# A change to a kernel

A Trainium2 kernel in Tile for eight cores. Each change is traced through the code before it is run; then its result is given, and at the end why.

## The inputs

From the reference program:

~~~python
kernel_name = 'mk_macaron_d1_jaxref_r8_60d043'
_drawn_inputs = setup_float32
def setup_float32(seed: int=0):
    np.random.seed(seed)
    _w = jnp.asarray
    def _L0_attn_setup():
        import jax, jax.numpy as jnp
        import numpy as np
        B, N, DIM = (2, 256, 256)
        HEADS, DIM_HEAD, GQA = (16, 64, 4)
        KV_HEADS = HEADS // GQA
        DIM_INNER = HEADS * DIM_HEAD
        KV_INNER = KV_HEADS * DIM_HEAD
        THETA = 10000.0
        def _rotate_half(t):
            t1, t2 = jnp.split(t, 2, axis=-1)
            return jnp.concatenate([-t2, t1], axis=-1)
        key = jax.random.key(0)
        k1, k2, k3 = jax.random.split(key, 3)
        x = jax.random.normal(k1, (B, N, DIM), dtype=jnp.float32)
        gamma = jnp.ones((DIM,), dtype=jnp.float32)
        w_qkv = jax.random.normal(k2, (DIM, DIM_INNER + 2 * KV_INNER), dtype=jnp.float32) * DIM ** (-0.5)
        w_out = jax.random.normal(k3, (DIM_INNER, DIM), dtype=jnp.float32) * DIM_INNER ** (-0.5)
        return {'x': x, 'gamma': gamma, 'w_qkv': w_qkv, 'w_out': w_out}
    _L0_attn_in = _L0_attn_setup()
    def _L0_ffn_setup():
        import jax, jax.numpy as jnp
        import numpy as np
        DIM_IN = 256
        DIM_HIDDEN = 1024
        key = jax.random.key(0)
        k_x, k_g, k_u, k_d = jax.random.split(key, 4)
        s_in = 1.0 / np.sqrt(DIM_IN)
        s_hid = 1.0 / np.sqrt(DIM_HIDDEN)
        x = jax.random.normal(k_x, (4, 256, DIM_IN), dtype=jnp.float32)
        w_gate = jax.random.uniform(k_g, (DIM_HIDDEN, DIM_IN), jnp.float32, -s_in, s_in)
        w_up = jax.random.uniform(k_u, (DIM_HIDDEN, DIM_IN), jnp.float32, -s_in, s_in)
        w_down = jax.random.uniform(k_d, (DIM_IN, DIM_HIDDEN), jnp.float32, -s_hid, s_hid)
        return {'x': x, 'w_gate': w_gate, 'w_up': w_up, 'w_down': w_down}
    _L0_ffn_in = _L0_ffn_setup()
    _d = {'L0_attn_x': _L0_attn_in['x'], 'L0_attn_gamma': _L0_attn_in['gamma'], 'L0_attn_w_qkv': _L0_attn_in['w_qkv'], 'L0_attn_w_out': _L0_attn_in['w_out'], 'L0_ffn_w_gate': _L0_ffn_in['w_gate'], 'L0_ffn_w_up': _L0_ffn_in['w_up'], 'L0_ffn_w_down': _L0_ffn_in['w_down']}
    _x0 = _d['L0_attn_x']
    _d['L0_attn_x'] = jax.random.normal(jax.random.fold_in(jax.random.key(0), 1), (8, 256, 256), dtype=_x0.dtype)
    del _x0
    return _d
def setup_float32(seed=0):
    import zlib
    import numpy as np
    out = dict(_drawn_inputs(seed))
    spreads = {'L0_attn_gamma': (1.0, 0.2)}
    factors = {}
    for name, (base, spread) in spreads.items():
        noise = np.random.default_rng([zlib.crc32(name.encode()), seed]).standard_normal(out[name].shape)
        drawn = base * np.exp(spread * noise) if base else spread * noise
        out[name] = jnp.asarray(drawn.astype(out[name].dtype))
    for name, factor in factors.items():
        out[name] = (out[name] * factor).astype(out[name].dtype)
    return out
def setup_inputs():
    return {k: jnp.asarray(v).astype(jnp.bfloat16) for k, v in setup_float32(0).items()}
~~~

## The kernel

This version passes the check below.

~~~python
import itertools
import ml_dtypes
import numpy as np
from concourse import mybir
from concourse.libnrt import (
    PhysicalAddress,
    get_dma_mask_from_physical,
    logical_to_physical_core_id,
)
from concourse.masks import make_identity
BF = mybir.dt.bfloat16
F32 = mybir.dt.float32
ALU = mybir.AluOpType
ACT = mybir.ActivationFunctionType
ORDER = (
    "warm.PE.0 fill.PE bn10.V ra1.PE.1 ra0.PE.2 bn11.V Tu.PE.3 fill.PE ag10.V fill.PE ag11.V "
    "ve10.V fill.PE eTu.V fill.PE pw10.P Twg0a.PE.4 ve11.V pw11.P Twg0b.PE bu.P xn10.V T10.PE.5 "
    "ewg0.V Td.PE.6 eT10.A Twg1a.PE.7 eTd.A Twg1b.PE xn11.V gf00.PE.3 ewg1.V T11.PE.5 bd.P "
    "uf00.PE.4 sgf00.A gf01.PE.6 eT11.A hf00.V uf01.PE.0 sgf01.A gf10.PE.7 hf01.V dn10a.PE "
    "sgf10.A uf10.PE.3 dn10b.PE hf10.V wrk.A gf11.PE.5 bn20.V uf11.PE.4 sgf11.A ag20.V xg20.V "
    "pw20.P dn11a.PE tbE.A hf11.V rf20.P T20.PE.6 rh20.P eT20.V rb20.PE.0 dn11b.PE cs0.V x10.A "
    "k0.PE.7 bn21.V q00.PE.3 ag21.V ek0.A xg21.V pw21.P rp0.PE.5 v0.PE.4 eq00.A t20.V T21.PE.6 "
    "rf21.P q01.PE.0 rh21.P t10.V eT21.A qc00.P qs00.V x11.A rb21.PE.2 k1.PE.7 eq01.A kc0.V "
    "ks0.V q11.PE.3 cs1.V ev0.A qs01.V ek1.A S000.PE.61 qc01.V eq11.A t21.V q10.PE.0 x000.A "
    "t11.V qs11.V S010.PE.24 x010.A m00.P ks1.V kc1.V eq10.A v1.PE.7 qc11.V m01.P av00.PE.3 "
    "x020.A S111.PE.61 qc10.V qs10.P x030.A rc00.V ev1.V S110.PE.02 on00.V x131.A av01.PE.4 "
    "m03.V m02.P x130.A ot00.PE.7 S100.PE.31 rc01.V eo00.V x120.A m13.P on01.V av02.PE.2 x100.A "
    "av03.PE.7 pj00.PE rc02.V rc03.V S101.PE.40 on02.V x121.A on03.V x110.A ot01.PE.3 m12.P "
    "ot03.PE.2 x101.A ot02.PE.6 eo01.V av13.PE.7 eo03.V av12.PE.1 x111.A eo02.V m10.P rc13.V "
    "pj03.PE rc12.V tbS.A pj01.PE on13.V pj02.PE m11.P on12.V av10.PE.3 bn30.V ot12.PE.4 "
    "av11.PE.2 rc10.V ag30.V ot13.PE.6 on10.V x20.A rp1.PE.0 eo13.A ve30.V rc11.V ot10.PE.7 "
    "xm30.V pw30.P eo12.A pj13.PE on11.V eo10.A T30.PE.1 flag1.V rb30.PE.5 ot11.PE.3 et30.A "
    "pj10.PE eo11.V flagm.PE.6 pj12.PE eT30.V pj11.PE flag2.V gs00.PE.4 bn31.V gs01.PE.2 ag31.V "
    "x21.A ve31.V sgs00.A pw31.P xm31.V us00.PE.7 sgs01.A us01.PE.1 hs00.V T31.PE.3 rb31.PE.5 "
    "hs01.V et31.A dn30a.PE.6 eT31.V dn30b.PE yo0.V "
)
TAIL = (
    "gs10.PE.0 us10.PE.4 sgs10.A gs11.PE.2 hs10.V ubs11.PE.7 sgs11.A uas11.PE.3 dn31p.PE.1 "
    "has11.V hbs11.V dn31q.PE dn31r.PE yo1.V "
)
def input_shard_spec():
    eight = ("core_a", "core_b", "hbm")
    return {
        "L0_attn_x": (eight, None, None),
        "L0_ffn_w_up": (eight, None),
        "L0_ffn_w_down": (None, eight),
    }
def _consts():
    inv = 10000.0 ** (-(np.arange(0, 64, 2, dtype=np.float32) / 64))
    fr = inv[np.arange(128) % 32][:, None] * np.arange(256, dtype=np.float32)[None, :]
    mask = (np.arange(128)[:, None] <= np.arange(128)[None, :]).astype(np.float32)
    return np.concatenate([np.cos(fr), np.sin(fr), mask], axis=1).astype(ml_dtypes.bfloat16)
def kernel(tc, ins, outs):
    nc = tc.nc
    x_d = ins["L0_attn_x"]
    out = outs[0]
    cst_d = nc.inline_tensor(_consts(), name="rope_consts")
    S2 = range(2)
    with (
        tc.sbuf_pool(name="w", bufs=1) as wp,
        tc.psum_pool(name="ps", bufs=1) as pp,
    ):
        def sb(shape, name, dt=BF):
            return wp.tile(shape, dt, name=name)
        def sb2(shape, name, dt=BF):
            return [sb(shape, f"{name}{s}", dt) for s in S2]
        banks = []
        turn = itertools.cycle(range(8))
        def bank(shape, name, dt=F32):
            k = banks.pop(0) if banks else next(turn)
            return pp.tile(shape, dt, name=name, tag=f"b{k}", bufs=1)
        xin = sb([128, 2, 256], "xin")
        wg = sb([128, 8, 256], "wg")
        wu = sb([128, 256], "wu")
        wd = sb([128, 2, 128], "wd")
        uT = sb([128, 2, 128], "uT")
        dT = sb([128, 256], "dT")
        wqkv = sb([128, 2, 1536], "wqkv")
        wo = sb([128, 8, 256], "wo")
        cst = sb([128, 640], "cst")
        gam = sb([128, 256], "gam")
        wgT = sb([128, 2, 1024], "wgT")
        wuT = sb([128, 8, 256], "wuT")
        wdT = sb([128, 8, 256], "wdT")
        wrk = sb([128, 2, 4, 64], "wrk")
        ident = sb([128, 128], "ident")
        ident2 = sb([128, 128], "ident2")
        mhalf = sb([128, 1], "mhalf", F32)
        V = sb([128, 2, 4, 65], "V")
        warm = sb([128, 512], "warm")
        trig2 = cst[:, 0:512].rearrange("p (k t) -> p k t", k=2)
        mask = cst[:, 512:640]
        RMAX = (4 * 1e-5 / 2.56e26) ** -0.5
        wg_d = ins["L0_ffn_w_gate"][:, :].rearrange("(t p) d -> p t d", p=128)
        wo_d = ins["L0_attn_w_out"][:, :].rearrange("(i s kv d) c -> s i d kv c", i=2, s=2, kv=4, d=64)
        gam_d = ins["L0_attn_gamma"][:].unsqueeze(0).to_broadcast([128, 256])
        wqkv_d = ins["L0_attn_w_qkv"][:, :].rearrange("(c p) h -> p c h", p=128)
        nc.sync.dma_start(out=xin[:], in_=x_d[0].rearrange("(s p) d -> p s d", p=128))
        nc.scalar.dma_start(out=wu[:], in_=ins["L0_ffn_w_up"][:, :])
        nc.sync.dma_start(out=wg[:, 0:4, :], in_=wg_d[:, 0:4, :])
        nc.sync.dma_start(out=wg[:, 4:8, :], in_=wg_d[:, 4:8, :])
        nc.sync.dma_start(
            out=wd[:], in_=ins["L0_ffn_w_down"][:, :].rearrange("(c p) h -> p c h", p=128)
        )
        nc.sync.dma_start(out=gam[:], in_=gam_d)
        nc.scalar.preload_act_table(ACT.Silu)
        def later_loads(after):
            loads = [
                nc.sync.dma_start(out=wqkv[:, :, 1024:1536], in_=wqkv_d[:, :, 1024:1536]),
                nc.sync.dma_start(out=cst[:], in_=cst_d[:, :]),
                nc.sync.dma_start(out=wqkv[:, :, 0:1024], in_=wqkv_d[:, :, 0:1024]),
            ]
            for s in S2:
                for i in S2:
                    loads.append(nc.sync.dma_start(
                        out=wo[s * 64 : s * 64 + 64, :, :].rearrange("d (kv i) c -> i d kv c", i=2)[i],
                        in_=wo_d[s, i],
                    ))
            for ld in loads:
                tc.add_manual_dep(
                    ld.ins, after.ins.name,
                    mybir.DependencyInfo(mybir.DependencyClass.Sync, mybir.DependencyReason.DATA),
                    reason="behind the broadcasts")
        NEAR, FAR = range(1, 4), range(4, 8)
        gat = [[sb([128, len(g), 256], f"gat{s}{k}") for k, g in enumerate((NEAR, FAR))] for s in S2]
        landing = [wuT[:], wdT[:]] + [g[:] for p in gat for g in p]
        yo = sb2([128, 256], "yo")
        x1 = sb2([128, 256], "x1")
        x2 = sb2([128, 256], "x2", F32)
        xT1 = sb2([128, 2, 128], "xT1")
        xT2 = sb2([128, 2, 128], "xT2")
        xT3 = sb2([128, 2, 128], "xT3")
        xTc = sb2([128, 2, 128], "xTc")
        rw = sb2([128, 1], "rw", F32)
        rh = {f"{n}{s}": sb([128, 1], f"rh{n}{s}") for n in "23" for s in S2}
        csr = sb2([128, 2, 128], "csr")
        h1 = sb2([128, 8, 128], "h1")
        h2 = sb2([128, 8, 128], "h2")
        qb = sb2([128, 8, 128], "qb")
        kb = sb2([128, 4, 128], "kb")
        qc = sb2([128, 8, 128], "qc")
        qs = sb2([128, 8, 128], "qs")
        kc = sb2([128, 2, 128], "kc")
        ks = sb2([128, 2, 128], "ks")
        t1 = sb2([128, 4, 128], "t1")
        t2 = sb2([128, 4, 128], "t2")
        oT = sb2([128, 8, 128], "oT")
        stt = {f"{n}{s}": sb([128, 6], f"st{n}{s}", F32) for n in "123" for s in S2}
        mvt = {f"{n}{s}": sb([128, 2], f"mv{n}{s}", F32) for n in "123" for s in S2}
        vet = {f"{n}{s}": sb([128, 1], f"ve{n}{s}", F32) for n in "123" for s in S2}
        rst = {f"{n}{s}": sb([128, 1], f"rs{n}{s}", F32) for n in "123" for s in S2}
        xnt = {f"{n}{s}": sb([128, 256], f"xn{n}{s}") for n in "123" for s in S2}
        B = {}
        Pt = {}
        on = {}
        rcall = sb([128, 2, 16], "rcall", F32)
        def copy(e, dst, src):
            return (nc.vector.tensor_copy if e == "V" else nc.scalar.copy)(dst, src)
        def mul(o, a, b, e="V"):
            (nc.gpsimd if e == "P" else nc.vector).tensor_tensor(out=o, in0=a, in1=b, op=ALU.mult)
        def trig(t, s, n):
            return csr[s][:, t, :].unsqueeze(1).to_broadcast([128, n, 128])
        STEP = {}
        SPLIT = ("s11",)
        def step(name, fn):
            STEP[name] = fn
        def f_warm(e):
            B["warm"] = w = bank([128, 512], "warmps")
            for _ in range(4):
                nc.tensor.matmul(w[:], lhsT=warm[:, 0:128], rhs=warm[:], start=True, stop=True)
        step("warm", f_warm)
        step("fill", lambda e: nc.tensor.matmul(
            B["warm"][:, 0:128], lhsT=warm[:, 0:128], rhs=warm[:, 0:128], start=True, stop=True))
        def mk_share(k, src, own, every, sem):
            def tr(e):
                B["T" + k] = tp = bank([128, 256], "T" + k, BF)
                for c in S2:
                    nc.tensor.transpose(tp[:, c * 128 : c * 128 + 128], src[c], ident[:])
            def ev(e):
                i = copy(e, own, B["T" + k][:])
                if k == "d":
                    later_loads(i)
            def send(e):
                inc = cc.remote_dma_broadcast_einops(
                    every[:], own, remote_sem=cc.sems[sem], repeat="R p f -> S p R f")
                cc.wait_inc(cc.sems[sem], inc, acquire=[every[:]])
            step("T" + k, tr)
            step("eT" + k, ev)
            step("b" + k, send)
        mk_share("u", [wu[:, 0:128], wu[:, 128:256]], uT[:].rearrange("p c q -> p (c q)"), wuT, 4)
        mk_share("d", [wd[:, 0, :], wd[:, 1, :]], dT[:], wdT, 5)
        def ln_src(n, s):
            return xin[:, s, :] if n == "1" else B[f"y{1 if n == '2' else 2}{s}"][:]
        def mk_ln(n, s):
            i = f"{n}{s}"
            src = lambda: ln_src(n, s)
            st, mv, ve, rs, xn = stt[i], mvt[i], vet[i], rst[i], xnt[i]
            dst = {"1": xT1, "2": xT2, "3": xTc}[n][s]
            step("bn" + i, lambda e: nc.vector.bn_stats(out=st[:], in_=src()))
            step("ag" + i, lambda e: nc.vector.bn_aggr(out=mv[:], in_=st[:]))
            if n != "2":
                step("ve" + i, lambda e: nc.vector.tensor_scalar_add(ve[:], mv[:, 1:2], 1e-5))
            if n == "1":
                step("xn" + i, lambda e: nc.vector.tensor_scalar(
                    out=xn[:], in0=src(), scalar1=mv[:, 0:1], scalar2=rs[:, 0:1],
                    op0=ALU.subtract, op1=ALU.mult))
            if n == "2":
                step("xg" + i, lambda e: nc.vector.scalar_tensor_tensor(
                    out=xn[:], in0=src(), scalar=mv[:, 0:1], in1=gam[:],
                    op0=ALU.subtract, op1=ALU.mult))
                step("rf" + i, lambda e: nc.gpsimd.tensor_scalar_min(rs[:], rw[s][:], RMAX))
                step("rh" + i, lambda e: nc.gpsimd.tensor_scalar_min(rh[i][:], rw[s][:], RMAX))
            if n == "3":
                step("xm" + i, lambda e: nc.vector.tensor_scalar(
                    out=xn[:], in0=x2[s][:], scalar1=mv[:, 0:1], scalar2=None, op0=ALU.subtract))
            pw_out = {"1": lambda: rs, "2": lambda: rw[s], "3": lambda: rh[i]}[n]()
            pw_in = mv[:, 1:2] if n == "2" else ve[:]
            step("pw" + i, lambda e: nc.gpsimd.tensor_tensor(
                out=pw_out[:], in0=pw_in, in1=mhalf[:], op=ALU.pow))
            def tr(e):
                B["T" + i] = tp = bank([128, 2, 128], "T" + i, BF)
                for c in S2:
                    nc.tensor.transpose(tp[:, c, :], xn[:, c * 128 : c * 128 + 128], ident[:])
            def rb(e):
                B["rb" + i] = bank([128, 128], "rb" + i)
                nc.tensor.matmul(
                    B["rb" + i][:], lhsT=rh[i][:, 0:1].to_broadcast([128, 128]), rhs=ident[:],
                    start=True, stop=True)
            step("T" + i, tr)
            step(("et" if n == "3" else "eT") + i, lambda e: copy(e, dst[:], B["T" + i][:]))
            if n != "1":
                step("rb" + i, rb)
            if n == "2":
                step(f"cs{s}", lambda e: nc.vector.tensor_tensor(
                    out=csr[s][:], in0=trig2[:, :, s * 128 : s * 128 + 128],
                    in1=B["rb" + i][:].unsqueeze(1).to_broadcast([128, 2, 128]), op=ALU.mult))
            if n == "3":
                step("eT" + i, lambda e: nc.vector.tensor_tensor(
                    out=xT3[s][:], in0=xTc[s][:], in1=B["rb" + i][:].unsqueeze(1).to_broadcast([128, 2, 128]),
                    op=ALU.mult))
        for n in "123":
            for s in S2:
                mk_ln(n, s)
        def mk_wgu(k, w, wT, half):
            i = f"w{k}{half}"
            def tr(tiles):
                def f(e):
                    if tiles[0] == 0:
                        B[i] = bank([128, 2, 4, 128], i, BF)
                    for c in S2:
                        for t in tiles:
                            nc.tensor.transpose(
                                B[i][:, c, t, :], w[:, half * 4 + t, c * 128 : c * 128 + 128], ident[:])
                return f
            step("T" + i + "a", tr((0, 1)))
            step("T" + i + "b", tr((2, 3)))
            step("e" + i, lambda e: copy(
                e, wT[:, :, half * 512 : half * 512 + 512],
                B[i][:].rearrange("p c t q -> p c (t q)")))
        for half in S2:
            mk_wgu("g", wg, wgT, half)
        w_g = lambda t, c: wgT[:, c, t * 128 : t * 128 + 128]
        w_u = lambda t, c: wuT[:, t, c * 128 : c * 128 + 128]
        def mk_up(nm, s, xT, h, j):
            i = f"{nm}{s}{j}"
            sg = sb([128, 4, 128], "sg" + i)
            def proj(k, w, a0, n):
                def f(e):
                    B[k + i] = p = bank([128, n, 128], k + i)
                    for a in range(n):
                        t = j * 4 + a0 + a
                        for c in S2:
                            nc.tensor.matmul(
                                p[:, a, :], lhsT=w(t, c), rhs=xT[:, c, :],
                                start=(c == 0), stop=(c == 1))
                return f
            def prod(k, a0, n):
                return lambda e: mul(
                    h[:, j * 4 + a0 : j * 4 + a0 + n, :], B[k + i][:], sg[:, a0 : a0 + n, :])
            step("g" + i, proj("g", w_g, 0, 4))
            step("sg" + i, lambda e: nc.scalar.activation(out=sg[:], in_=B["g" + i][:], func=ACT.Silu))
            if i in SPLIT:
                for k, a0 in (("ua", 0), ("ub", 2)):
                    step(k + i, proj(k, w_u, a0, 2))
                    step("h" + k[1] + i, prod(k, a0, 2))
            else:
                step("u" + i, proj("u", w_u, 0, 4))
                step("h" + i, prod("u", 0, 4))
        for s in S2:
            for j in S2:
                mk_up("f", s, xT1[s], h1[s], j)
                mk_up("s", s, xT3[s], h2[s], j)
        def down(y, h, half, first):
            for t in range(half * 4, half * 4 + 4):
                nc.tensor.matmul(y, lhsT=h[:, t, :], rhs=wdT[:, t, :], start=(first and t == 0), stop=(t == 7))
        def mk_down(s):
            def a3(e):
                B[f"y3{s}"] = bank([128, 256], f"y3{s}")
                down(B[f"y3{s}"][:], h2[s], 0, True)
            def part(tiles):
                def f(e):
                    if tiles[0] == 0:
                        B["y31"] = bank([128, 256], "y31")
                    for t in tiles:
                        nc.tensor.matmul(
                            B["y31"][:], lhsT=h2[1][:, t, :], rhs=wdT[:, t, :], start=(t == 0), stop=(t == 7))
                return f
            if s == 1:
                for k, tiles in (("p", (0, 1, 2, 3)), ("q", (4, 5)), ("r", (6, 7))):
                    step("dn31" + k, part(tiles))
            step(f"dn1{s}a", lambda e: down(B[f"y1{s}"][:], h1[s], 0, False))
            step(f"dn1{s}b", lambda e: down(B[f"y1{s}"][:], h1[s], 1, False))
            if s == 0:
                step("dn30a", a3)
                step("dn30b", lambda e: down(B["y30"][:], h2[0], 1, True))
            step(f"yo{s}", lambda e: nc.vector.scalar_tensor_tensor(
                out=yo[s][:], in0=B[f"y3{s}"][:], scalar=0.5, in1=x2[s][:], op0=ALU.mult, op1=ALU.add))
            step(f"x1{s}", lambda e: nc.scalar.activation(
                out=x1[s][:], in_=B[f"y1{s}"][:], func=ACT.Copy, scale=0.5))
            step(f"x2{s}", lambda e: nc.scalar.copy(x2[s][:], B[f"y2{s}"][:]))
        def f_wrk(e):
            wk = wqkv[:, :, 1024:1280].rearrange("p c (v h d) -> p c v h d", v=4, h=2)
            wr = wrk[:].rearrange("p c v (h d) -> p c v h d", h=2)
            if e == "A":
                nc.scalar.mul(wr[:, :, :, 0, :], wk[:, :, :, 1, :], -1.0)
                nc.scalar.copy(wr[:, :, :, 1, :], wk[:, :, :, 0, :])
            else:
                nc.gpsimd.tensor_scalar_mul(wr[:, :, :, 0, :], wk[:, :, :, 1, :], -1.0)
                nc.gpsimd.tensor_copy(wr[:, :, :, 1, :], wk[:, :, :, 0, :])
        step("wrk", f_wrk)
        def mk_qkv(s):
            def k_(e):
                B[f"k{s}"] = kp = bank([128, 4, 128], f"kp{s}")
                for i in range(4):
                    for c in S2:
                        if i < 2:
                            w = wqkv[:, c, 1024 + i * 128 : 1024 + i * 128 + 128]
                        else:
                            w = wrk[:, c, 2 * (i - 2) : 2 * (i - 2) + 2, :]
                        nc.tensor.matmul(
                            kp[:, i, :], lhsT=w, rhs=xT2[s][:, c, :], start=(c == 0), stop=(c == 1))
            def q_(hf):
                def f(e):
                    B[f"q{s}{hf}"] = qp = bank([128, 4, 128], f"qp{s}{hf}")
                    for i in range(4):
                        t = 2 * i + hf
                        for c in S2:
                            nc.tensor.matmul(
                                qp[:, i, :], lhsT=wqkv[:, c, t * 128 : t * 128 + 128],
                                rhs=xT2[s][:, c, :], start=(c == 0), stop=(c == 1))
                return f
            def v_(e):
                B[f"v{s}"] = vp = bank([128, 4, 64], f"vp{s}")
                for c in S2:
                    nc.tensor.matmul(
                        vp[:], lhsT=xT2[s][:, c, :], rhs=wqkv[:, c, 1280:1536],
                        start=(c == 0), stop=(c == 1))
            step(f"k{s}", k_)
            step(f"ek{s}", lambda e: copy(e, kb[s][:], B[f"k{s}"][:]))
            step(f"t1{s}", lambda e: mul(t1[s][:], kb[s][:], trig(0, s, 4)))
            step(f"t2{s}", lambda e: mul(t2[s][:], kb[s][:], trig(1, s, 4)))
            step(f"kc{s}", lambda e: nc.vector.tensor_tensor(
                out=kc[s][:], in0=t1[s][:, 0:2, :], in1=t2[s][:, 2:4, :], op=ALU.add))
            step(f"ks{s}", lambda e: nc.vector.tensor_tensor(
                out=ks[s][:], in0=t2[s][:, 0:2, :], in1=t1[s][:, 2:4, :], op=ALU.subtract))
            step(f"v{s}", v_)
            def ev(e):
                o, i_, sc = V[:, s, :, 0:64], B[f"v{s}"][:], rst[f"2{s}"][:, 0:1]
                if e == "V":
                    nc.vector.tensor_scalar_mul(o, i_, sc)
                else:
                    nc.scalar.activation(out=o, in_=i_, func=ACT.Copy, scale=sc)
            step(f"ev{s}", ev)
            for hf in S2:
                sl = slice(hf * 4, hf * 4 + 4)
                step(f"q{s}{hf}", q_(hf))
                step(f"eq{s}{hf}", lambda e, hf=hf, sl=sl: copy(e, qb[s][:, sl, :], B[f"q{s}{hf}"][:]))
                step(f"qc{s}{hf}", lambda e, sl=sl: mul(qc[s][:, sl, :], qb[s][:, sl, :], trig(0, s, 4), e))
                step(f"qs{s}{hf}", lambda e, sl=sl: mul(qs[s][:, sl, :], qb[s][:, sl, :], trig(1, s, 4), e))
        def STEP_score(s, u, kt, row_max=None):
                i = f"{s}{u}{kt}"
                sp = [bank([128, 4, 128], f"S{i}{r}") for r in S2]
                for n, (kk, qq) in enumerate(((kc, qc), (ks, qs))):
                    for r in S2:
                        rows = slice(r * 64, r * 64 + 64)
                        nc.tensor.matmul(
                            sp[r][:], lhsT=kk[kt][rows, u, :], rhs=qq[s][rows, 4 * u : 4 * u + 4, :],
                            start=(n == 0), stop=(n == 1 and row_max is None))
                for r in S2:
                    B[f"S{s}{2 * u + r}{kt}"] = sp[r]
                    if row_max is not None:
                        nc.tensor.matmul(
                            sp[r][:], lhsT=ones[0:16, :], rhs=row_max(2 * u + r), start=False, stop=True)
        def mk_score(s, u, kt):
            step(f"S{s}{u}{kt}", lambda e: STEP_score(s, u, kt))
        def mk_exp(s, kv, kt):
            i = f"{s}{kv}{kt}"
            p = Pt[s, kv, kt] = sb([128, 4, 128], "P" + i)
            step("x" + i, lambda e: nc.scalar.activation(
                out=p[:], in_=B["S" + i][:], func=ACT.Exp, scale=0.125))
            def m(e):
                if e == "P":
                    nc.gpsimd.affine_select(
                        out=p[:], in_=p[:], pattern=[[0, 4], [1, 128]], compare_op=ALU.is_ge,
                        fill=0.0, base=0, channel_multiplier=-1)
                else:
                    mul(p[:], p[:], mask.unsqueeze(1).to_broadcast([128, 4, 128]))
            if kt == s:
                step(f"m{s}{kv}", m)
        done = [0, 0]
        def mk_resid(s):
            def r1(e):
                B[f"y1{s}"] = y = bank([128, 256], f"y1{s}")
                nc.tensor.matmul(y[:], lhsT=ident2[:], rhs=xin[:, s, :], start=True, stop=False)
            def r2(e):
                B[f"y2{s}"] = y = bank([128, 256], f"y2{s}")
                nc.tensor.matmul(y[:], lhsT=ident[:], rhs=x1[s][:], start=True, stop=False)
            step(f"ra{s}", r1)
            step(f"rp{s}", r2)
        def mk_av(s, kv):
            i = f"{s}{kv}"
            rc = rcall[:, s, 4 * kv : 4 * kv + 4].unsqueeze(2)
            o = on[s, kv] = sb([128, 4, 64], "on" + i)
            def av(e):
                B["av" + i] = a = bank([128, 4, 65], "av" + i)
                for j in range(4):
                    for kt in range(s + 1):
                        nc.tensor.matmul(
                            a[:, j, :], lhsT=Pt[s, kv, kt][:, j, :], rhs=V[:, kt, kv, :],
                            start=(kt == 0), stop=(kt == s))
            def ot(e):
                B["ot" + i] = tp = bank([128, 2, 128], "ot" + i, BF)
                for j in S2:
                    nc.tensor.transpose(tp[:, j, :], o[:, 2 * j : 2 * j + 2, :], ident[:])
            def pj(e):
                done[s] += 1
                for t in (2 * kv, 2 * kv + 1):
                    nc.tensor.matmul(
                        B[f"y2{s}"][:], lhsT=oT[s][:, t, :], rhs=wo[:, t, :],
                        start=False, stop=(done[s] % 4 == 0 and t % 2 == 1))
            step("av" + i, av)
            step("rc" + i, lambda e: nc.vector.reciprocal(rc, B["av" + i][:, :, 64:65]))
            step("on" + i, lambda e: mul(o[:], B["av" + i][:, :, 0:64], rc.to_broadcast([128, 4, 64])))
            step("ot" + i, ot)
            step("eo" + i, lambda e: copy(e, oT[s][:, 2 * kv : 2 * kv + 2, :], B["ot" + i][:]))
            step("pj" + i, pj)
        for s in S2:
            mk_down(s)
            mk_resid(s)
            mk_qkv(s)
            for kt in range(s + 1):
                for u in S2:
                    mk_score(s, u, kt)
                for kv in range(4):
                    mk_exp(s, kv, kt)
            for kv in range(4):
                mk_av(s, kv)
        step("tbE", lambda e: nc.scalar.preload_act_table(ACT.Exp))
        step("tbS", lambda e: nc.scalar.preload_act_table(ACT.Silu))
        ones = sb([128, 128], "ones")
        fl1 = sb([128, 32], "fl1", F32)
        fl2 = sb([128, 32], "fl2")
        good = sb([1, 1], "good", mybir.dt.int32)
        def f_flag1(e):
            r = rcall[:].rearrange("p s h -> p (s h)")
            nc.vector.tensor_scalar(out=fl1[:], in0=r, scalar1=1e-25, scalar2=None, op0=ALU.is_ge)
            nc.vector.scalar_tensor_tensor(
                out=fl2[:], in0=r, scalar=1e25, in1=fl1[:], op0=ALU.is_le, op1=ALU.mult)
        def f_flagm(e):
            B["flag"] = bank([128, 32], "flag")
            nc.tensor.matmul(B["flag"][:], lhsT=ones[:], rhs=fl2[:], start=True, stop=True)
        def f_flag2(e):
            with nc.allow_low_precision("exact small counts"):
                nc.vector.tensor_reduce(out=good[:], in_=B["flag"][0:1, :], axis=mybir.AxisListType.X, op=ALU.add)
        step("flag1", f_flag1)
        step("flagm", f_flagm)
        step("flag2", f_flag2)
        def fallback():
            negm = sb([128, 128], "negm")
            nc.gpsimd.memset(negm[:], 0.0)
            nc.gpsimd.affine_select(
                out=negm[:], in_=negm[:], pattern=[[-1, 128]], compare_op=ALU.is_ge,
                fill=-3.0e38, base=0, channel_multiplier=1)
            mx = sb([128, 2, 2, 16], "mx", F32)
            mneg = sb([128, 2, 16], "mneg")
            mT = sb([16, 2, 128], "mT")
            mdiag = sb([16, 2, 16, 128], "mdiag")
            for s in S2:
                for kv in range(4):
                    u, r = kv // 2, kv % 2
                    rows = slice(r * 64, r * 64 + 64)
                    for kt in range(s + 1):
                        sp = bank([128, 4, 128], f"N{s}{kv}{kt}")
                        for i in range(4):
                            for n, (kk, qq) in enumerate(((kc, qc), (ks, qs))):
                                nc.tensor.matmul(
                                    sp[:, i, :], lhsT=qq[s][rows, 4 * u + i, :], rhs=kk[kt][rows, u, :],
                                    start=(n == 0), stop=(n == 1))
                        src = sp
                        if kt == s:
                            src = sb([128, 4, 128], f"msk{s}{kv}", F32)
                            nc.vector.tensor_tensor(
                                out=src[:], in0=sp[:], in1=negm[:].unsqueeze(1).to_broadcast([128, 4, 128]),
                                op=ALU.add)
                        nc.vector.tensor_reduce(
                            out=mx[:, s, kt, 4 * kv : 4 * kv + 4], in_=src[:],
                            axis=mybir.AxisListType.X, op=ALU.max)
                if s == 1:
                    nc.vector.tensor_tensor(out=mx[:, 1, 0, :], in0=mx[:, 1, 0, :], in1=mx[:, 1, 1, :], op=ALU.max)
                nc.vector.tensor_scalar_mul(mneg[:, s, :], mx[:, s, 0, :], -1.0)
                tp = bank([16, 128], f"mTp{s}", BF)
                nc.tensor.transpose(tp[:], mneg[:, s, :], ident[:])
                nc.vector.tensor_copy(mT[:, s, :], tp[:])
                mul(mdiag[:, s, :, :], mT[:, s, :].unsqueeze(1).to_broadcast([16, 16, 128]),
                    ident[0:16, 0:16].unsqueeze(2).to_broadcast([16, 16, 128]))
            for s in S2:
                for kt in range(s + 1):
                    for u in S2:
                        STEP_score(s, u, kt, lambda kv: mdiag[:, s, 4 * kv : 4 * kv + 4, :])
                        for kv in (2 * u, 2 * u + 1):
                            STEP[f"x{s}{kv}{kt}"]("A")
                            if kt == s:
                                STEP[f"m{s}{kv}"]("P")
                for kv in range(4):
                    for n, e in (("av", "PE"), ("rc", "V"), ("on", "V"), ("ot", "PE"), ("eo", "V"), ("pj", "PE")):
                        if n == "pj" and kv == 0:
                            STEP[f"rp{s}"]("PE")
                        STEP[f"{n}{s}{kv}"](e)
                for n, e in (("bn3", "V"), ("x2", "A"), ("ag3", "V"), ("ve3", "V"), ("pw3", "P"),
                             ("xm3", "V"), ("T3", "PE"), ("et3", "V"), ("rb3", "PE"), ("eT3", "V")):
                    STEP[f"{n}{s}"](e)
            nc.scalar.preload_act_table(ACT.Silu)
            for j in S2:
                for n, e in (("gs", "PE"), ("us", "PE"), ("sgs", "A"), ("hs", "V")):
                    STEP[f"{n}0{j}"](e)
            STEP["dn30a"]("PE")
            STEP["dn30b"]("PE")
            redo = sb([128, 256], "redo")
            nc.vector.scalar_tensor_tensor(
                out=redo[:], in0=B["y30"][:], scalar=0.5, in1=x2[0][:], op0=ALU.mult, op1=ALU.add)
            nc.gpsimd.tensor_copy(yo[0][:], redo[:])
        def run(order):
            for item in order.split():
                name, e, given = (item + ".").split(".")[:3]
                banks[:] = map(int, given)
                STEP[name](e)
            banks.clear()
        def guarded_tail():
            v = nc.values_load(good[0:1, 0:1], min_val=0, max_val=8192)
            with tc.If(v == 128 * 32) as ok:
                run(TAIL)
            with ok.Else():
                fallback()
                run(TAIL)
        with tc.collective(replica_groups=[list(range(8))], shared_outs=landing, sems=6) as cc:
            with tc.manual_schedule(
                engines={
                    mybir.EngineType.PE,
                    mybir.EngineType.Activation,
                    mybir.EngineType.DVE,
                    mybir.EngineType.Pool,
                }
            ):
                nc.vector.memset(warm[:], 0.0)
                make_identity(nc, ident[:])
                nc.gpsimd.memset(ident2[:], 0.0)
                nc.gpsimd.affine_select(
                    out=ident2[:], in_=ident2[:], compare_op=ALU.not_equal, fill=2.0, base=0,
                    pattern=[[-1, 128]], channel_multiplier=1)
                nc.gpsimd.memset(mhalf[:], -0.5)
                nc.gpsimd.memset(ones[:], 1.0)
                nc.gpsimd.memset(V[:, :, :, 64:65], 1.0)
                run(ORDER)
                guarded_tail()
            for arm in tc.SwitchCoreId([mybir.EngineType.Pool, mybir.EngineType.SP, mybir.EngineType.Activation], n=128):
                rank = arm.logical % 8
                root = arm.logical - rank
                phys = lambda lg: logical_to_physical_core_id(lg, arm.node_id_4, trn_type="TRN2")
                if rank:
                    dst = phys(root)
                    pa = PhysicalAddress.from_phys(dst, node_id=arm.node_id_4)
                    k = rank >= 4
                    for s in S2:
                        cc.remote_dma(
                            gat[s][k][:, rank - (4 if k else 1), :], yo[s][:], remote_sem=cc.sems[2 * s + k],
                            pid=pa.pnc, routing_id=pa.rid,
                            dma_engine_mask=get_dma_mask_from_physical(arm.pa.phys, dst),
                        )
                else:
                    cc.wait_entry_barrier(synchronizes=[g[:] for p in gat for g in p])
                    for s in S2:
                        rows = slice(s * 128, s * 128 + 128)
                        nc.scalar.dma_start(out=out[0, rows, :], in_=yo[s][:])
                        for k, g in enumerate((NEAR, FAR)):
                            inc = sum(
                                bin(get_dma_mask_from_physical(phys(root + r), phys(root))).count("1") for r in g
                            )
                            cc.wait_inc(cc.sems[2 * s + k], inc, acquire=[gat[s][k][:]])
                            nc.sync.dma_start(
                                out=out[g[0] : g[-1] + 1, rows, :].rearrange("b p d -> p b d"), in_=gat[s][k][:]
                            )
~~~

## The check

Each version is built for the chip and then run in the instruction-level simulator with its race detector on. The run must end, and the outputs must be finite and agree with the reference within bounds. A version can fail by a data race, a semaphore race, a deadlock, NaN or inf, wrong values, a read of memory that it has not written, or a refusal by the build. The simulator fills memory that was never written with NaN and refuses most reads of bytes that still belong to an earlier tile. Tile gives a tile its slot at its first write; tiles of one tag take their slots in the order in which the code first writes them, while other ready work may be reordered; a deadlock over slots is found when the kernel is built. The race detector takes semaphore waits and drains, with what follows from them, as order. Queue order serves between TensorE's matmuls and transposes, except in the row-tile case below; on another engine it does not order a compute instruction's write after an earlier compute instruction's read, whatever the distance. It also counts as data races, when nothing orders them, two engines on one PSUM bank and 32-partition quadrant, reads included; two matmuls from different row tiles of one tiling mode into one bank and quadrant; and two Pool instructions in which different Q7 cores both read or both write the same 16 partitions, the cores being counted from each operand's start partition. A wait on an engine's compute instruction covers its earlier compute instructions. Most reads of SBUF or PSUM bytes last written under another tensor's name are refused, padding included.

## Change 1, to the kernel above

~~~diff
--- before.py
+++ after.py
@@ -13,30 +13,31 @@
 ALU = mybir.AluOpType
 ACT = mybir.ActivationFunctionType
 ORDER = (
-    "warm.PE.0 fill.PE bn10.V ra1.PE.1 ra0.PE.2 bn11.V Tu.PE.3 fill.PE ag10.V fill.PE ag11.V "
+    "warm.PE.0 fill.PE bn10.V ra0.PE.1 ra1.PE.2 bn11.V Tu.PE.3 fill.PE ag10.V fill.PE ag11.V "
     "ve10.V fill.PE eTu.V fill.PE pw10.P Twg0a.PE.4 ve11.V pw11.P Twg0b.PE bu.P xn10.V T10.PE.5 "
     "ewg0.V Td.PE.6 eT10.A Twg1a.PE.7 eTd.A Twg1b.PE xn11.V gf00.PE.3 ewg1.V T11.PE.5 bd.P "
     "uf00.PE.4 sgf00.A gf01.PE.6 eT11.A hf00.V uf01.PE.0 sgf01.A gf10.PE.7 hf01.V dn10a.PE "
     "sgf10.A uf10.PE.3 dn10b.PE hf10.V wrk.A gf11.PE.5 bn20.V uf11.PE.4 sgf11.A ag20.V xg20.V "
-    "pw20.P dn11a.PE tbE.A hf11.V rf20.P T20.PE.6 rh20.P eT20.V rb20.PE.0 dn11b.PE cs0.V x10.A "
-    "k0.PE.7 bn21.V q00.PE.3 ag21.V ek0.A xg21.V pw21.P rp0.PE.5 v0.PE.4 eq00.A t20.V T21.PE.6 "
-    "rf21.P q01.PE.0 rh21.P t10.V eT21.A qc00.P qs00.V x11.A rb21.PE.2 k1.PE.7 eq01.A kc0.V "
-    "ks0.V q11.PE.3 cs1.V ev0.A qs01.V ek1.A S000.PE.61 qc01.V eq11.A t21.V q10.PE.0 x000.A "
-    "t11.V qs11.V S010.PE.24 x010.A m00.P ks1.V kc1.V eq10.A v1.PE.7 qc11.V m01.P av00.PE.3 "
-    "x020.A S111.PE.61 qc10.V qs10.P x030.A rc00.V ev1.V S110.PE.02 on00.V x131.A av01.PE.4 "
-    "m03.V m02.P x130.A ot00.PE.7 S100.PE.31 rc01.V eo00.V x120.A m13.P on01.V av02.PE.2 x100.A "
-    "av03.PE.7 pj00.PE rc02.V rc03.V S101.PE.40 on02.V x121.A on03.V x110.A ot01.PE.3 m12.P "
-    "ot03.PE.2 x101.A ot02.PE.6 eo01.V av13.PE.7 eo03.V av12.PE.1 x111.A eo02.V m10.P rc13.V "
-    "pj03.PE rc12.V tbS.A pj01.PE on13.V pj02.PE m11.P on12.V av10.PE.3 bn30.V ot12.PE.4 "
-    "av11.PE.2 rc10.V ag30.V ot13.PE.6 on10.V x20.A rp1.PE.0 eo13.A ve30.V rc11.V ot10.PE.7 "
-    "xm30.V pw30.P eo12.A pj13.PE on11.V eo10.A T30.PE.1 flag1.V rb30.PE.5 ot11.PE.3 et30.A "
-    "pj10.PE eo11.V flagm.PE.6 pj12.PE eT30.V pj11.PE flag2.V gs00.PE.4 bn31.V gs01.PE.2 ag31.V "
-    "x21.A ve31.V sgs00.A pw31.P xm31.V us00.PE.7 sgs01.A us01.PE.1 hs00.V T31.PE.3 rb31.PE.5 "
-    "hs01.V et31.A dn30a.PE.6 eT31.V dn30b.PE yo0.V "
+    "pw20.P dn11a.PE tbE.A hf11.V rh20.P T20.PE.6 rf20.P rb20.PE.0 eT20.V dn11b.PE cs0.V x10.A "
+    "k0.PE.7 bn21.V q01.PE.3 ag21.V ek0.A xg21.V pw21.P v0.PE.5 eq01.A rp0.PE.4 t10.V T21.PE.6 "
+    "rf21.P q00.PE.0 rh21.P t20.V eT21.A qc01.P qs01.V x11.A rb21.PE.1 q10.PE.7 eq00.A kc0.V "
+    "ks0.V k1.PE.3 cs1.V eq10.A qc00.V S010.PE.62 qs00.V ek1.A qc10.P qs10.V S000.PE.01 x030.A "
+    "t21.V t11.V q11.PE.7 x020.A m03.P ev0.V x010.A v1.PE.3 kc1.V m02.P S100.PE.26 eq11.V x000.A "
+    "m01.P ks1.V av03.PE.5 ev1.A qs11.V av02.PE.1 S101.PE.70 x110.A m00.P qc11.V x100.A rc03.V "
+    "rc02.V S110.PE.36 on03.V x111.A on02.V av00.PE.2 av01.PE.5 x101.A S111.PE.10 rc00.V m11.P "
+    "rc01.V on00.V x130.A on01.V m10.P ot02.PE.7 x121.A ot00.PE.2 av11.PE.6 eo02.V eo00.V "
+    "ot01.PE.5 x131.A av10.PE.7 rc11.V m12.P eo01.V ot03.PE.1 x120.A on11.V pj02.PE m13.P "
+    "pj01.PE eo03.V tbS.A rc10.V pj00.PE on10.V pj03.PE av13.PE.2 bn30.V ot10.PE.0 av12.PE.5 "
+    "rc13.V ag30.V ot11.PE.6 x20.A on13.V rp1.PE.3 eo11.A ve30.V rc12.V ot13.PE.1 xm30.V pw30.P "
+    "pj11.PE on12.V eo13.A T30.PE.7 eo10.V rb30.PE.4 ot12.PE.2 et30.A flag1.V pj13.PE eo12.A "
+    "pj10.PE eT30.V flagm.PE.6 pj12.PE flag2.V gs00.PE.1 bn31.V us00.PE.5 ag31.V x21.A ve31.V "
+    "sgs00.A us01.PE.0 pw31.P xm31.V hs00.V T31.PE.7 rb31.PE.2 gs01.PE.4 et31.A dn30a.PE.6 "
+    "eT31.V sgs01.A gs10.PE.3 hs01.V ubs10.PE.1 sgs10.A uas10.PE.5 gs11.PE.7 hbs10.V dn30b.PE "
+    "has10.V sgs11.A uas11.PE.2 yo0.V dn31p.PE.4 ubs11.PE.0 has11.V dn31q.PE hbs11.V ucs11.PE.3 "
+    "dn31r.PE hcs11.V dn31s.PE dn31t.PE "
 )
 TAIL = (
-    "gs10.PE.0 us10.PE.4 sgs10.A gs11.PE.2 hs10.V ubs11.PE.7 sgs11.A uas11.PE.3 dn31p.PE.1 "
-    "has11.V hbs11.V dn31q.PE dn31r.PE yo1.V "
+    "yo1.V "
 )
 def input_shard_spec():
     eight = ("core_a", "core_b", "hbm")
@@ -66,8 +67,9 @@
             return [sb(shape, f"{name}{s}", dt) for s in S2]
         banks = []
         turn = itertools.cycle(range(8))
+        held = set()
         def bank(shape, name, dt=F32):
-            k = banks.pop(0) if banks else next(turn)
+            k = banks.pop(0) if banks else next(t for t in turn if t not in held)
             return pp.tile(shape, dt, name=name, tag=f"b{k}", bufs=1)
         xin = sb([128, 2, 256], "xin")
         wg = sb([128, 8, 256], "wg")
@@ -161,7 +163,7 @@
         def trig(t, s, n):
             return csr[s][:, t, :].unsqueeze(1).to_broadcast([128, n, 128])
         STEP = {}
-        SPLIT = ("s11",)
+        SPLIT = {"s10": (2, 2), "s11": (2, 1, 1)}
         def step(name, fn):
             STEP[name] = fn
         def f_warm(e):
@@ -280,9 +282,11 @@
             step("g" + i, proj("g", w_g, 0, 4))
             step("sg" + i, lambda e: nc.scalar.activation(out=sg[:], in_=B["g" + i][:], func=ACT.Silu))
             if i in SPLIT:
-                for k, a0 in (("ua", 0), ("ub", 2)):
-                    step(k + i, proj(k, w_u, a0, 2))
-                    step("h" + k[1] + i, prod(k, a0, 2))
+                a0 = 0
+                for k, n in zip("abc", SPLIT[i]):
+                    step("u" + k + i, proj("u" + k, w_u, a0, n))
+                    step("h" + k + i, prod("u" + k, a0, n))
+                    a0 += n
             else:
                 step("u" + i, proj("u", w_u, 0, 4))
                 step("h" + i, prod("u", 0, 4))
@@ -299,14 +303,15 @@
                 down(B[f"y3{s}"][:], h2[s], 0, True)
             def part(tiles):
                 def f(e):
-                    if tiles[0] == 0:
+                    if tiles[0] == 0 and not held:
+                        held.add(banks[0])
                         B["y31"] = bank([128, 256], "y31")
                     for t in tiles:
                         nc.tensor.matmul(
                             B["y31"][:], lhsT=h2[1][:, t, :], rhs=wdT[:, t, :], start=(t == 0), stop=(t == 7))
                 return f
             if s == 1:
-                for k, tiles in (("p", (0, 1, 2, 3)), ("q", (4, 5)), ("r", (6, 7))):
+                for k, tiles in (("p", (0, 1)), ("q", (2, 3)), ("r", (4, 5)), ("s", (6,)), ("t", (7,))):
                     step("dn31" + k, part(tiles))
             step(f"dn1{s}a", lambda e: down(B[f"y1{s}"][:], h1[s], 0, False))
             step(f"dn1{s}b", lambda e: down(B[f"y1{s}"][:], h1[s], 1, False))
@@ -530,15 +535,14 @@
                              ("xm3", "V"), ("T3", "PE"), ("et3", "V"), ("rb3", "PE"), ("eT3", "V")):
                     STEP[f"{n}{s}"](e)
             nc.scalar.preload_act_table(ACT.Silu)
-            for j in S2:
-                for n, e in (("gs", "PE"), ("us", "PE"), ("sgs", "A"), ("hs", "V")):
-                    STEP[f"{n}0{j}"](e)
-            STEP["dn30a"]("PE")
-            STEP["dn30b"]("PE")
+            run("gs00.PE us00.PE sgs00.A hs00.V gs01.PE us01.PE sgs01.A hs01.V dn30a.PE dn30b.PE")
             redo = sb([128, 256], "redo")
             nc.vector.scalar_tensor_tensor(
                 out=redo[:], in0=B["y30"][:], scalar=0.5, in1=x2[0][:], op0=ALU.mult, op1=ALU.add)
             nc.gpsimd.tensor_copy(yo[0][:], redo[:])
+            again = "gs10.PE sgs10.A uas10.PE has10.V ubs10.PE hbs10.V gs11.PE sgs11.A uas11.PE has11.V "
+            again += "ubs11.PE hbs11.V ucs11.PE hcs11.V dn31p.PE dn31q.PE dn31r.PE dn31s.PE dn31t.PE"
+            run(again)
         def run(order):
             for item in order.split():
                 name, e, given = (item + ".").split(".")[:3]
~~~

### Trace

1. Hunks in diff order.
 - `ORDER` swaps the banks of `ra0` and `ra1`, reorders attention with new banks, and takes in the last FFN (`gs10` to `dn31t`). `TAIL` keeps only `yo1.V`.
 - `bank()` skips banks in `held` when it uses `turn`.
 - `SPLIT` becomes a dict, giving steps `uas10/ubs10` (2+2 tiles) and `uas11/ubs11/ucs11` (2+1+1).
 - `part` allocates y31 once and puts its bank in `held`. Its pieces become p(0,1), q(2,3), r(4,5), s(6), t(7).
 - `fallback` runs the s=0 FFN through `run`, then a string `again`.

2. Tile draws dependences from code order, so every `ORDER` item needs its inputs written earlier in the string, and a bank's next tile is safe if it comes after the last listed reader of the old one. First part: y10 is in bank 1 (`ra0.PE.1`), y11 in bank 2. Bank 5: T10 is read by `eT10.A` before `T11.PE.5`; `eT11.A` comes before `gf11.PE.5`. Bank 6: Td (`eTd.A`), then gf01 (`sgf01.A`), then `T20.PE.6`. Bank 0: warm, uf01 (`hf01.V`), `rb20.PE.0`. No bank is retaken early here.

3. Middle, by bank.
 - Bank 1: y10 is read by bn20, xg20 and `x10.A`, all before `rb21.PE.1`. `cs1.V` precedes `S000.PE.01`, whose r=1 half (kv1) is in bank 1. `x010.A` precedes `av02.PE.1`, and `on02.V` precedes `S111.PE.10` (kv2 in bank 1). `x121.A` precedes `ot03.PE.1`, `eo03.V` precedes `ot13.PE.1`, `eo13.A` precedes `gs00.PE.1`, and `sgs00.A` precedes `ubs10.PE.1`.
 - Bank 2: y11's last reader `x11.A` precedes S010 (kv3). Then x030, S100 (kv0), x100, av00, on00, ot00, eo00, av13, on13, ot12, eo12, rb31, eT31, uas11.
 - Bank 0: cs0, q00, eq00, S000 (kv0), x000, S101 (kv1), x111, S111 (kv3), x131, ot10, eo10, us01, hs01, ubs11.

4. Remaining banks.
 - Bank 3: q01/eq01, k1/ek1, v1/ev1, S110 kv2/x120, then rp1 (y21). y21 lives through the pj1x steps and is read by bn31 and x21 before `gs10.PE.3`. `sgs10.A` precedes `ucs11.PE.3`.
 - Bank 4: hf11 precedes rp0 (y20). bn30 and x20 precede rb30. eT30 precedes gs01. sgs01 precedes `dn31p.PE.4`.
 - Bank 5: v0/ev0, av03/on03, av01/on01, ot01/eo01, av12/on12, us00/hs00, uas10.
 - Bank 6: eT21, S010 kv2/x020, S100 kv1/x110, S110 kv3/x130, av11/on11, ot11/eo11, flagm/flag2, then y30 until yo0.
 - Bank 7: k0/ek0, q10/eq10, q11/`eq11.V`, S101 kv0/x101, ot02/eo02, av10/on10, T30/et30, T31/et31, gs11/sgs11.
 Each reader stands before the next owner, so one linear order satisfies every slot wait and no cycle forms.

5. Is any score read before its q or k? `q_(hf)` takes t = 2i+hf into slice hf, so u=1 wants hf=1. S010 follows kc0, ks0, `qc01.P` and `qs01.V`. S000 follows qc00 and qs00. S100 wants q10's halves: `qc10.P qs10.V` stand before it. S101 also wants kc1 and ks1, both listed before. S110 and S111 follow `qs11.V` and `qc11.V`, which follow `eq11.V`. kc0 has t10 and t20 before it; kc1 has t21 and t11. All are written first.

6. Softmax side. ev0 follows v0 and rf20; ev1 follows v1 and rf21. m03, m02, m01 and m00 precede their avs. av11 has x110, x111, m11; av10 has x100, x101, m10; av13 and av12 come after m13 and m12. All twelve exps stand between `tbE.A` and `tbS.A`, and no Silu does. flag1 follows all eight rc steps. Each pj follows its eo and its rp: pj02 after `rp0.PE.4`, pj11 after `rp1.PE.3`. bn30 follows all four pj0x, and bn31 follows pj12, the fourth of s=1, so `done[s] % 4 == 0` puts stop on the last matmul.

7. Row tiles: the halves r=0 (rows 0-63) and r=1 (rows 64-127) go to separate banks 6/2, 0/1, 2/6, 7/0, 3/6, 1/0. When bank 2 passes from S010's r=1 to S100's r=0, x030 lies between and the slot wait covers it. Bank 6 changes from S010's r=0 to S100's r=1 with x020 between. No two row tiles of one tiling mode meet in a bank.

8. Split FFN. For s11, j=1: a0 = 0, 2, 3 with n = 2, 1, 1 gives h2[1] tiles 4-5, 6, 7. For s10: tiles 0-1 and 2-3. `prod` takes k, a0, n as arguments, so late binding does not bite. In `ORDER`, dn31p (0,1) follows has10; q (2,3) follows hbs10; r (4,5) follows has11; s (6) follows hbs11; t (7) follows hcs11. start falls only on t=0 and stop only on t=7. Bank 4 takes no other group meanwhile, so no first matmul clears its bits; the Trainium skill's PSUM page makes that the danger.

9. Operands: `h` products read one PSUM tensor and SBUF `sg`, on Vector. `qc01.P` and `qc10.P` read SBUF `qb` and `csr`, legal for Pool, which cannot reach PSUM.

10. `held`: at `dn31p.PE.4`, `banks` is [4], so `held.add(banks[0])` stores 4 and `bank` then pops it. In `fallback`, `run` gives `map(int, "")`, so banks is empty; `held` is nonempty, so the branch is skipped and `B["y31"]` is rewritten with start on t=0. Would `banks[0]` raise there? `not held` closes that. `run` is bound before `guarded_tail()` is called.

11. Does a seven-bank rotation trap y2 in `fallback`? After `rp{s}` come av and ot for kv 1..3, six allocations on the six other banks. The seventh, T3, takes y2's bank after bn3 and x2 were coded. It fits exactly. Scores use two banks, read at once. y30 is allocated at dn30a and read by `redo` before `again` begins. In `again`, every g and u tile is consumed before seven more allocations.

12. Guard: x2[1], h2[1] and y31 are all rebuilt in Else before `run(TAIL)`; in the If arm `yo1.V` reads the y31 and x2[1] made by `ORDER`. yo0 is overwritten only in Else. `done` grows to 8, and modulo 4 still holds. With these inputs the flag follows the same rcall test, and only the summation order over kv changes, a rounding matter.

13. Weighing: no fault was found. The riskiest new access is y31, written before the If and rewritten or read inside its arms. It is closed by `t not in held` together with `if tiles[0] == 0 and not held`. What remains is the tight seven-bank rotation and the long order string, both of which traced through. The forecast is that the version passes.

Verdict before the run: it passes the check (chance of passing: 90 in 100).

### Result

The version passed the check.

## Why change 1 passed

A near version deadlocked:

~~~text
concourse.bass_interp.DeadlockException: Deadlock detected!
Tile mTp0_927 (needed by I-928, InstMatmult from kernel.py::515) is waiting for a slot of tag 'b4' of pool 'ps' (bufs=1); all of that tag's slots are held by y31_835.
If the tiles on a line above must be live at the same time, raise bufs= for their tag or give some of them another tag.
Core 0, ins I-929, InstTensorCopy from kernel.py::516 deadlocked waiting for instruction I-928, InstMatmult from kernel.py::515 to complete in instruction I-929
Core 0, ins I-930, InstTensorTensor from kernel.py::161 deadlocked waiting for instruction I-929, InstTensorCopy from kernel.py::516 to complete in instruction I-930
[cut]
~~~

From that version to this one:

~~~diff
--- before.py
+++ after.py
@@ -68,6 +68,7 @@
         banks = []
         turn = itertools.cycle(range(8))
+        held = set()
         def bank(shape, name, dt=F32):
-            k = banks.pop(0) if banks else next(turn)
+            k = banks.pop(0) if banks else next(t for t in turn if t not in held)
             return pp.tile(shape, dt, name=name, tag=f"b{k}", bufs=1)
         xin = sb([128, 2, 256], "xin")
@@ -303,5 +304,6 @@
             def part(tiles):
                 def f(e):
-                    if tiles[0] == 0:
+                    if tiles[0] == 0 and not held:
+                        held.add(banks[0])
                         B["y31"] = bank([128, 256], "y31")
                     for t in tiles:
@@ -534,12 +536,12 @@
                     STEP[f"{n}{s}"](e)
             nc.scalar.preload_act_table(ACT.Silu)
-            again = "gs00.PE us00.PE sgs00.A hs00.V gs01.PE us01.PE sgs01.A hs01.V dn30a.PE dn30b.PE "
-            again += "gs10.PE sgs10.A uas10.PE has10.V ubs10.PE hbs10.V gs11.PE sgs11.A uas11.PE has11.V "
-            again += "ubs11.PE hbs11.V ucs11.PE hcs11.V dn31p.PE dn31q.PE dn31r.PE dn31s.PE dn31t.PE"
-            run(again)
+            run("gs00.PE us00.PE sgs00.A hs00.V gs01.PE us01.PE sgs01.A hs01.V dn30a.PE dn30b.PE")
             redo = sb([128, 256], "redo")
             nc.vector.scalar_tensor_tensor(
                 out=redo[:], in0=B["y30"][:], scalar=0.5, in1=x2[0][:], op0=ALU.mult, op1=ALU.add)
             nc.gpsimd.tensor_copy(yo[0][:], redo[:])
+            again = "gs10.PE sgs10.A uas10.PE has10.V ubs10.PE hbs10.V gs11.PE sgs11.A uas11.PE has11.V "
+            again += "ubs11.PE hbs11.V ucs11.PE hcs11.V dn31p.PE dn31q.PE dn31r.PE dn31s.PE dn31t.PE"
+            run(again)
         def run(order):
             for item in order.split():
~~~

The easiest place to break was the Else arm. y31 is now written by `dn31p.PE.4` before the If, and its only reader on the fast path, `yo1.V`, sits in `TAIL` inside the arms. Bank 4 is therefore still occupied when `fallback()` hands out banks through `turn`. With `pp` at `bufs=1`, any fallback tile tagged `b4` must wait for it.

The near version used `next(turn)`. Every allocating item in `ORDER` names its bank, so `turn` starts fallback at 0. The four `N0…` score tiles for s=0 take banks 0 to 3, and the fifth allocation, `mTp0`, takes `b4`. The message names exactly that pair: mTp0_927 waits and y31_835 holds.

Here `held.add(banks[0])` stores 4, and `next(t for t in turn if t not in held)` skips it. In Else, `tiles[0] == 0 and not held` keeps `B["y31"]` on the same tile, and the recomputed group begins with `start=(t == 0)`. The message reports that y31_835 holds the only slot of `b4`; that a slot is kept until every access to its tile is done is how Tile releases tiles, and the message does not state it. That the reader in the arm is what keeps y31_835 alive is likely; the message does not name it.

On a chip. No chip run of this version is shown, and a pass in the simulator leaves that open.

The trace in hindsight. The forecast was right. Step 10 decided it: it followed 4 into `held`, saw the empty `banks` in fallback, and showed that y31 is reused. Step 11 recounted the remaining seven-bank rotation correctly: after `rp{s}` come six allocations, and T3, the seventh, takes y2's bank after bn3 and x2. The pass settles the doubts about slots in the Else arm and about the long order string as far as the build and simulator go. No step rested on left-out lines.

To carry over. When a tile is moved ahead of an If while its reader stays inside the arms, count the bank rotation of the slow arm from its first allocation and check that it never asks for the bank still held.
